# A change to a kernel

A Trainium2 kernel in Tile for eight cores. Each change is traced through the code before it is run; then its result is given, and at the end why.

## The inputs

From the reference program:

~~~python
kernel_name = 'mk_seq_preln_d1_jaxref_r8_f33dcc'
~~~

The reference program's inputs, by name, type and shape, before any split over the cores:

~~~text
L0_attn_X: bfloat16 [1, 2048, 256]
L0_attn_ln_g: bfloat16 [256]
L0_attn_ln_b: bfloat16 [256]
L0_attn_Wq: bfloat16 [256, 256]
L0_attn_bq: bfloat16 [256]
L0_attn_Wk: bfloat16 [256, 256]
L0_attn_bk: bfloat16 [256]
L0_attn_Wv: bfloat16 [256, 256]
L0_attn_bv: bfloat16 [256]
L0_attn_Wo: bfloat16 [256, 256]
L0_attn_bo: bfloat16 [256]
L0_ffn_SU_ug: bfloat16 [256]
L0_ffn_SU_dp: bfloat16 [1024]
L0_ffn_Wscale_ug: bfloat16 [2048]
L0_ffn_Wscale_dp: bfloat16 [256]
L0_ffn_W_up: bfloat16 [1024, 256]
L0_ffn_W_gate: bfloat16 [1024, 256]
L0_ffn_W_down: bfloat16 [256, 1024]
~~~

## The kernel

This version passes the check below.

~~~python
import itertools
import numpy as np
import ml_dtypes
import concourse.bass as bass
from concourse import mybir
dt = mybir.dt
AF = mybir.ActivationFunctionType
ALU = mybir.AluOpType
AX = mybir.AxisListType
BF, F32, I32 = dt.bfloat16, dt.float32, dt.int32
G = [list(range(8))]
NEG = -1.0e9
EPS = 1e-5
MARGIN = 280.0
KEYS = 64
LMAX = 1e30
def _had(n):
    h = np.array([[1.0]], np.float32)
    while h.shape[0] < n:
        h = np.block([[h, h], [h, -h]])
    return h
def _blk(a):
    return a.reshape(2, 128, 256).transpose(1, 0, 2).reshape(128, 512)
_CW = {}
NC0 = 128 * 3 + 2
def _consts():
    p = np.arange(128)
    tri = np.where(p[:, None] > p[None, :], NEG, 0.0)
    hm = np.zeros((128, 2), np.float32)
    for h in range(2):
        hm[32 * h:32 * h + 32, h] = 1.0
    half = np.concatenate([np.eye(128)[:, 64 * (r % 2):64 * (r % 2) + 64] for r in range(8)], 1)
    parts = [
        ("ident", np.eye(128)),
        ("tri", tri),
        ("maskq", np.concatenate([tri.T[:, 0:64]] * 2, 1)),
        ("hm", hm),
        ("maskf", tri.T),
        ("H", _blk(_had(256) / 16.0)),
        ("Hp", _had(128)),
        ("Hn", -_had(128)),
        ("half", half),
    ]
    off = 0
    for n, a in parts:
        _CW[n] = (off, off + a.shape[1])
        off += a.shape[1]
    return np.concatenate([a for _, a in parts], 1).astype(np.float32).astype(ml_dtypes.bfloat16)
def input_shard_spec():
    ax = ("core_a", "core_b", "hbm")
    return {
        "L0_attn_Wq": (None, ax),
        "L0_attn_Wk": (None, ax),
        "L0_attn_Wv": (None, ax),
        "L0_attn_bq": (ax,),
        "L0_attn_bk": (ax,),
        "L0_attn_bv": (ax,),
        "L0_ffn_W_up": (ax, None),
        "L0_ffn_W_gate": (ax, None),
        "L0_ffn_W_down": (ax, None),
        "L0_ffn_Wscale_dp": (ax,),
    }
def kernel(tc, ins, outs):
    nc = tc.nc
    V, A, T, P, SY = nc.vector, nc.scalar, nc.tensor, nc.gpsimd, nc.sync
    I = {k.split("_", 1)[1]: v for k, v in ins.items()}
    out = outs[0]
    cdram = nc.inline_tensor(_consts(), name="consts")
    ncw = cdram.shape[1] - 512
    eng = mybir.EngineType
    with (
        tc.tile_pool(name="sb", bufs=1) as sb,
        tc.tile_pool(name="wk", bufs=2) as wk,
        tc.tile_pool(name="pp", bufs=5) as pp,
        tc.tile_pool(name="psS", bufs=2, space=bass.MemoryType.PSUM) as psS,
        tc.tile_pool(name="psA", bufs=1, space=bass.MemoryType.PSUM) as psA,
        tc.tile_pool(name="psM", bufs=3, space=bass.MemoryType.PSUM) as psM,
    ):
        def m(shape, d, name):
            return psM.tile(shape, d, name=name, tag="m")
        def cc(n, a=None, b=None):
            o, e = _CW[n]
            return cst[:, o + (a or 0): (e if b is None else o + b)]
        def gather(dst, src):
            with tc.collective(replica_groups=G, shared_outs=[dst], sems=1) as cl:
                (r,) = cl.sems
                inc = cl.remote_dma_broadcast_einops(dst, src, remote_sem=r, repeat="R p f -> S p R f")
                cl.wait_inc(r, inc, acquire=[dst])
        xs = sb.tile([128, 2, 256], BF, name="xs")
        xr = I["attn_X"][0].rearrange("(c r j) d -> r c j d", c=4, r=8)
        cst = sb.tile([128, ncw], BF, name="cst")
        gb = sb.tile([128, 2, 2], BF, name="gb")
        wraw = sb.tile([128, 3, 2, 32], BF, name="wraw")
        braw = sb.tile([1, 3, 32], BF, name="braw")
        with tc.manual_schedule(engines={eng.SP, eng.Activation}):
            pid = SY.partition_id()
            for t in range(2):
                SY.dma_start(xs[:, t, :], xr[bass.ds(pid, 1), 2 * t:2 * t + 2].rearrange("r c j d -> (r c) j d"))
            A.dma_start(cst[:, 0:NC0], cdram[:, 0:NC0])
            A.dma_start(gb[:, 0, :], I["attn_ln_g"].rearrange("(k p) -> p k", p=128))
            A.dma_start(gb[:, 1, :], I["attn_ln_b"].rearrange("(k p) -> p k", p=128))
            for i, n in ((1, "k"), (0, "q")):
                A.dma_start(wraw[:, i], I[f"attn_W{n}"].rearrange("(k p) c -> p k c", p=128))
            wsu = sb.tile([128, 2, 1], BF, name="wsu")
            wn = sb.tile([128, 2, 256], BF, name="wn")
            wsd = sb.tile([32, 1], BF, name="wsd")
            wd = sb.tile([32, 1024], BF, name="wd")
            su = sb.tile([128, 2], BF, name="su")
            sd = sb.tile([128, 8], BF, name="sd")
            x4 = sb.tile([64, 4, 256], BF, name="x4")
            bob = sb.tile([64, 256], BF, name="bob")
            wo = sb.tile([128, 2, 256], BF, name="wo")
            wqk = sb.tile([128, 2, 2, 128], BF, name="wqk")
            brow = sb.tile([1, 2, 128], BF, name="brow")
            hs = sb.tile([128, 64], BF, name="hs")
            SY.dma_start(wsu[:], I["ffn_Wscale_ug"].rearrange("(g r p) -> p g r", g=2, r=8)[:, :, bass.ds(pid, 1)])
            SY.dma_start(wn[:, 0, :], I["ffn_W_up"][:, :])
            SY.dma_start(wn[:, 1, :], I["ffn_W_gate"][:, :])
            SY.dma_start(wsd[:], I["ffn_Wscale_dp"].rearrange("(p o) -> p o", o=1))
            SY.dma_start(wd[:], I["ffn_W_down"][:, :])
            for i, n in ((1, "k"), (0, "q"), (2, "v")):
                SY.dma_start(braw[:, i, :], I[f"attn_b{n}"].rearrange("(o c) -> o c", o=1))
            SY.dma_start(cst[:, NC0:ncw], cdram[:, NC0:ncw])
            SY.dma_start(wraw[:, 2], I["attn_Wv"].rearrange("(k p) c -> p k c", p=128))
            SY.dma_start(su[:], I["ffn_SU_ug"].rearrange("(k p) -> p k", p=128))
            SY.dma_start(sd[:], I["ffn_SU_dp"].rearrange("(k p) -> p k", p=128))
            SY.dma_start(bob[:], I["attn_bo"].rearrange("(o d) -> o d", o=1).to_broadcast([64, 256]))
            SY.dma_start(x4[:].unsqueeze(1), xr[bass.ds(pid, 1)].rearrange("r c j d -> j r c d"))
            SY.dma_start(hs[:].unsqueeze(1), cdram[:, ncw:ncw + 512].rearrange("p (r n) -> p r n", r=8)[:, bass.ds(pid, 1), :])
            SY.dma_start(wo[:], I["attn_Wo"].rearrange("(k p) d -> p k d", p=128))
        warm = sb.tile([128, 512], BF, name="warm")
        onesr = sb.tile([1, 128], BF, name="onesr")
        onec = sb.tile([128, 1], BF, name="onec")
        gbf = sb.tile([128, 2, 2], F32, name="gbf")
        bcol = sb.tile([128, 4], F32, name="bcol")
        hmf = sb.tile([128, 2], F32, name="hmf")
        bvb = sb.tile([128, 32], F32, name="bvb")
        nb = sb.tile([128, 2, 256], BF, name="nb")
        xnT = sb.tile([128, 2, 2, 2, 64], BF, name="xnT")
        xa = [sb.tile([128, 8, 2, 64], BF, name=f"xa{c}") for c in range(2)]
        xa23 = sb.tile([128, 8, 2, 2, 64], BF, name="xa23")
        mhalf = sb.tile([128, 1], F32, name="mhalf")
        qT = [sb.tile([128, 512], BF, name=f"qT{c}") for c in range(4)]
        kT = [sb.tile([128, 2, 512], BF, name=f"kT{c}") for c in range(4)]
        va = [sb.tile([128, 4, 2, 32], BF, name=f"va{c}") for c in range(4)]
        cm = [sb.tile([128, 4, 128], BF, name=f"cm{c}") for c in range(4)]
        kz = sb.tile([128, 2, KEYS], BF, name="kz")
        xb = sb.tile([64, 4, 256], F32, name="xb")
        flg = sb.tile([128, 4, 8], F32, name="flg")
        ans = [sb.tile([128, 8, 32], BF, name=f"an{c}") for c in range(4)]
        rcv = [sb.tile([128, 8, 32], BF, name=f"rcv{c}") for c in range(4)]
        flall = sb.tile([128, 8, 2], BF, name="flall")
        wall = sb.tile([128, 8, 768], BF, name="wall")
        oall = [sb.tile([64, 8, 256], BF, name=f"oall{c}") for c in range(4)]
        oal = sb.tile([64, 8, 2, 128], BF, name="oal")
        def tok(c, k):
            return xa[c][:, :, k, :] if c < 2 else xa23[:, :, c - 2, k, :]
        def clear(c):
            P.memset(va[c][:], 0.0)
            P.memset(va[c][:, :, :, 16:17], 1.0)
            P.memset(cm[c][:], 0.0)
        mvs = [sb.tile([128, 2], F32, name=f"mv{t}") for t in range(2)]
        rss = [sb.tile([128, 1], F32, name=f"rs{t}") for t in range(2)]
        def stats(t):
            st = wk.tile([128, 6], F32, name="st")
            V.bn_stats(st[:], xs[:, t, :])
            V.bn_aggr(mvs[t][:], st[:])
            ve = wk.tile([128, 1], F32, name="ve")
            V.tensor_scalar(ve[:], mvs[t][:, 1:2], 1.0 + EPS, EPS * EPS, ALU.mult, ALU.add)
            P.tensor_tensor(rss[t][:], ve[:], mhalf[:], ALU.pow)
        def own(t):
            V.tensor_scalar(nb[:, t, :], xs[:, t, :], mvs[t][:, 0:1], rss[t][:], ALU.subtract, ALU.mult)
            if t == 0:
                V.tensor_copy(gbf[:], gb[:])
            pt = m([128, 2, 2, 64], BF, "pt")
            for k in range(2):
                T.transpose(pt[:, k].rearrange("p c n -> p (c n)"), nb[:, t, 128 * k:128 * k + 128], cc("ident"))
            for k in range(2):
                V.tensor_scalar(xnT[:, t, :, k, :], pt[:, k], gbf[:, 0, k:k + 1], gbf[:, 1, k:k + 1], ALU.mult, ALU.add)
            if t == 0:
                with tc.collective(replica_groups=G, shared_outs=[xa[0][:], xa[1][:]], sems=2) as cl:
                    for c in range(2):
                        inc = cl.remote_dma_broadcast_einops(
                            xa[c][:].rearrange("p R k n -> p R (k n)"), xnT[:, 0, c].rearrange("p k n -> p (k n)"),
                            remote_sem=cl.sems[c], repeat="R p f -> S p R f")
                    for c in range(2):
                        cl.wait_inc(cl.sems[c], inc, acquire=[xa[c][:]])
            else:
                gather(xa23[:].rearrange("p R c k n -> p R (c k n)"), xnT[:, 1].rearrange("p c k n -> p (c k n)"))
        def biases():
            pb_ = m([128, 34], F32, "pbias")
            for i in range(2):
                T.matmul(pb_[:, i:i + 1], lhsT=brow[:, i, :], rhs=onesr[:, 0:1], start=True, stop=True)
            T.matmul(pb_[:, 2:34], lhsT=onesr[:], rhs=braw[:, 2, :], start=True, stop=True)
            V.tensor_copy(bcol[:, 0:1], pb_[:, 0:1])
            V.tensor_scalar(bcol[:, 2:4], hmf[:], pb_[:, 1:2], None, ALU.mult)
            V.tensor_copy(bvb[:], pb_[:, 2:34])
        def proj_k(c):
            pk = m([128, 512], F32, "pk")
            for k in range(2):
                T.matmul(pk[:], lhsT=wqk[:, 1, k, :], rhs=tok(c, k), start=k == 0, stop=k == 1)
            return pk
        def evac_k(c, pk, e=None):
            if c == 0:
                for h in range(2):
                    A.activation(kz[:, h], pk[:, 0:KEYS], AF.Identity, bias=bcol[:, 2 + h:3 + h], scale=hmf[:, h:h + 1])
            for h in range(2):
                if c == 0 or e is A:
                    A.activation(kT[c][:, h], pk[:], AF.Identity, bias=bcol[:, 2 + h:3 + h], scale=hmf[:, h:h + 1])
                else:
                    V.tensor_scalar(kT[c][:, h], pk[:], hmf[:, h:h + 1], bcol[:, 2 + h:3 + h], ALU.mult, ALU.add)
        def proj_q(c):
            pq = m([128, 512], F32, "pq")
            for k in range(2):
                T.matmul(pq[:], lhsT=wqk[:, 0, k, :], rhs=tok(c, k), start=k == 0, stop=k == 1)
            return pq
        def evac_q(c, pq):
            V.tensor_scalar(qT[c][:], pq[:], bcol[:, 0:1], None, ALU.add)
        def proj_max(c):
            mx = wk.tile([128, 4, 2], F32, name="mx")
            pm = m([128, 4, 2, KEYS], F32, "pm")
            for j in range(4):
                first = c == 0 and j == 0
                T.matmul(pm[:, j], lhsT=qT[c][:, 128 * j:128 * j + 128], rhs=kz[:], start=True, stop=not first)
                if first:
                    T.matmul(pm[:, j].rearrange("p h n -> p (h n)"), lhsT=cc("ident"), rhs=cc("maskq"), start=False, stop=True)
            V.tensor_reduce(mx[:], pm[:], axis=AX.X, op=ALU.max)
            set_shift(c, mx)
        def set_shift(c, mx):
            V.tensor_scalar(cm[c][:, :, 0:64].rearrange("p j (h r) -> p j h r", h=2)[:, :, :, 16], mx[:], -1.0, -MARGIN,
                            ALU.mult, ALU.add)
        def proj_shift(c):
            ps = m([128, 4, 128], F32, "ps")
            for j in range(4):
                T.matmul(ps[:, j, :], lhsT=cm[c][:, j, :], rhs=cc("ident"), start=True, stop=True)
            V.tensor_tensor(qT[c][:], ps[:].rearrange("p j n -> p (j n)"), qT[c][:], ALU.add)
        def project(c):
            for i, f in ((0, evac_q), (1, evac_k)):
                p = m([128, 512], F32, "pj")
                for k in range(2):
                    T.matmul(p[:], lhsT=wqk[:, i, k, :], rhs=tok(c, k), start=k == 0, stop=k == 1)
                    if k:
                        f(c, p)
                    yield
            proj_max(c)
            yield
            proj_shift(c)
            yield
            yield from values(c)
        def values(c):
            pv = m([128, 4, 32], F32, "pv")
            for j in range(4):
                for e in range(2):
                    po = pv[64 * e:64 * e + 64, j, :]
                    for k in range(2):
                        T.matmul(po, lhsT=tok(c, k)[:, 2 * j + e, :],
                                 rhs=wraw[:, 2, k, :], start=k == 0, stop=k == 1)
                if j == 1 and c > 1:
                    yield
            V.tensor_tensor(va[c][:, :, :, 0:16], pv[:].rearrange("p j (h r) -> p j h r", h=2),
                            bvb[:].rearrange("p (h r) -> p h r", h=2).unsqueeze(1).to_broadcast([128, 4, 2, 16]), ALU.add)
            yield
        accs, Ss, prs, done = {}, {}, {}, {}
        def span(c, kb):
            return max(0, 128 * (kb - 4 * c))
        def scores(c, kb):
            kc, kj, q0, diag = kb // 4, kb % 4, span(c, kb), kb == 15
            S = Ss[c, kb] = psS.tile([128, 2, 512], F32, name="S", tag="S")
            for h in range(2):
                T.matmul(S[:, h, q0:512], lhsT=kT[kc][:, h, 128 * kj:128 * kj + 128], rhs=qT[c][:, q0:512],
                         start=True, stop=not diag)
                if diag:
                    T.matmul(S[:, h, q0:q0 + 128], lhsT=cc("ident"), rhs=cc("tri"), start=False, stop=True)
        def exps(c, kb):
            q0 = span(c, kb)
            pr = prs[c, kb] = pp.tile([128, 2, 512], BF, name="pr")
            A.activation(pr[:, :, q0:512], Ss.pop((c, kb))[:, :, q0:512], AF.Exp, scale=0.25)
            if 4 * c <= kb < 15:
                P.affine_select(out=pr[:, :, q0:q0 + 128], in_=pr[:, :, q0:q0 + 128], pattern=[[0, 2], [1, 128]],
                                compare_op=ALU.is_ge, fill=zero, base=0, channel_multiplier=-1)
        def av(c, kb):
            kc, kj = kb // 4, kb % 4
            if kb == 0:
                accs[c] = psA.tile([128, 4, 2, 17], F32, name="acc", tag="acc")
                T.matmul(accs[c][:].rearrange("p j h r -> p (j h r)"), lhsT=warm[:, 0:128], rhs=warm[:, 0:136], start=True, stop=True)
            pr = prs.pop((c, kb))
            for j in range(max(0, kb - 4 * c), 4):
                for h in range(2):
                    T.matmul(accs[c][:, j, h, :], lhsT=pr[:, h, 128 * j:128 * j + 128], rhs=va[kc][:, kj, h, 0:17],
                             start=False, stop=True, skip_group_check=True)
            done[c] = done.get(c, 0) + 1
            if done[c] == 4 * c + 4:
                rl = wk.tile([128, 4, 2], F32, name="rl")
                V.reciprocal(rl[:], accs[c][:, :, :, 16])
                for e in range(2):
                    V.tensor_tensor(ans[c][:].rearrange("p (j e) (h r) -> p j e h r", e=2, h=2)[:, :, e], accs[c][:, :, :, 0:16],
                                    rl[:].unsqueeze(3).to_broadcast([128, 4, 2, 16]), ALU.mult)
                V.tensor_scalar(flg[:, c].rearrange("p (s h) -> p s h", h=2), accs[c][:, :, :, 16], LMAX, None, ALU.is_le)
                send(c)
        def send(c):
            with tc.collective(replica_groups=G, shared_outs=[rcv[c][:]], sems=1) as cl:
                (r,) = cl.sems
                inc = cl.remote_dma_broadcast_einops(rcv[c][:], ans[c][:], remote_sem=r, rearrange="R p S f -> S p R f")
                cl.wait_inc(r, inc, acquire=[rcv[c][:]])
        def share_flags():
            fl = wk.tile([128, 2], BF, name="fl")
            V.tensor_reduce(fl[:, 0:1], flg[:].rearrange("p c s -> p (c s)"), axis=AX.X, op=ALU.min)
            V.tensor_copy(fl[:, 1:2], fl[:, 0:1])
            gather(flall[:], fl[:])
        wsuf = sb.tile([128, 2, 1], F32, name="wsuf")
        suf = sb.tile([128, 2], F32, name="suf")
        wdf = sb.tile([32, 1], F32, name="wdf")
        wsc = sb.tile([128, 2, 256], BF, name="wsc")
        wds = sb.tile([32, 1024], BF, name="wds")
        wT = sb.tile([128, 2, 256], BF, name="wT")
        wdt = sb.tile([128, 8, 32], BF, name="wdt")
        mine = sb.tile([128, 768], BF, name="mine")
        def prep_scale():
            A.copy(wsuf[:], wsu[:])
            for g in range(2):
                A.activation(wsc[:, g, :], wn[:, g, :], AF.Copy, scale=wsuf[:, g, :])
            A.mul(wdf[:], wsd[:], 1.0 / 32)
            A.activation(wds[:], wd[:], AF.Copy, scale=wdf[:])
        def prep_up():
            pw = m([128, 2, 2, 128], BF, "pw")
            for k in range(2):
                for g in range(2):
                    T.transpose(pw[:, k, g, :], wsc[:, g, 128 * k:128 * k + 128], cc("ident"))
            V.tensor_copy(wT[:], pw[:].rearrange("p k g n -> p k (g n)"))
        def prep_down():
            pd = m([128, 8, 32], BF, "pd")
            for j in range(8):
                T.transpose(pd[:, j, :], wds[:, 128 * j:128 * j + 128], cc("ident")[0:32, 0:32])
            V.tensor_copy(wdt[:], pd[:])
        def prep_hup():
            ph1 = m([128, 2, 256], F32, "ph1")
            for k in range(2):
                for j in range(2):
                    T.matmul(ph1[:, k, :], lhsT=cc("H", 256 * j + 128 * k, 256 * j + 128 * k + 128), rhs=wT[:, j, :],
                             start=j == 0, stop=j == 1)
            for k in range(2):
                V.tensor_scalar(mine[:, 256 * k:256 * k + 256], ph1[:, k, :], suf[:, k:k + 1], None, ALU.mult)
        def prep_hdown(ph, lo, hi):
            h8 = _had(8)
            for i in range(lo, hi):
                for j in range(8):
                    T.matmul(ph[:, i, :], lhsT=cc("Hp" if h8[i, j] > 0 else "Hn"), rhs=wdt[:, j, :],
                             start=j == 0, stop=j == 7)
            if hi == 8:
                V.tensor_tensor(mine[:, 512:768].rearrange("p (i o) -> p i o", i=8), ph[:],
                                sd[:].unsqueeze(2).to_broadcast([128, 8, 32]), ALU.mult)
        def gate_up(dst, c0, lo, hi, u):
            for i in range(lo, hi):
                for k in range(2):
                    T.matmul(dst[:, i - lo, :], lhsT=wall[:, i, 256 * k + c0:256 * k + c0 + 128], rhs=u[:, k, :],
                             start=k == 0, stop=k == 1)
        def down(po, zs, lo, hi):
            for i in range(lo, hi):
                T.matmul(po[:], lhsT=zs[:, i - lo, :], rhs=wall[:, :, 512 + 32 * i:544 + 32 * i], start=i == 0, stop=i == 7)
        def tail(c, last):
            hot = heat if last else (lambda n: None)
            hot(6)
            pa = m([128, 2, 64], F32, "pa")
            for k in range(2):
                T.matmul(pa[:, k, :], lhsT=rcv[c][:, 4 * k:4 * k + 4, :].rearrange("p r f -> p (r f)"), rhs=hs[:],
                         start=True, stop=True)
            aT = wk.tile([128, 2, 64], BF, name="aT")
            V.tensor_copy(aT[:], pa[:])
            yield
            hot(1)
            px = m([64, 256], F32, "px")
            for k in range(2):
                T.matmul(px[:], lhsT=aT[:, k, :], rhs=wo[:, k, :], start=k == 0, stop=k == 1)
            x2 = wk.tile([64, 256], F32, name="x2")
            V.tensor_tensor(x2[:], px[:], xb[:, c, :], ALU.add)
            st = wk.tile([64, 6], F32, name="st2")
            V.bn_stats(st[:], x2[:])
            mv = wk.tile([64, 2], F32, name="mv2")
            V.bn_aggr(mv[:], st[:])
            rs = wk.tile([64, 1], F32, name="rs2")
            ve = wk.tile([64, 1], F32, name="ve2")
            V.tensor_scalar(ve[:], mv[:, 1:2], EPS, None, ALU.add)
            yield
            yield
            P.tensor_tensor(rs[:], ve[:], mhalf[0:64, :], ALU.pow)
            if last:
                share_flags()
            yield
            n = wk.tile([64, 256], BF, name="n")
            V.tensor_scalar(n[:], x2[:], mv[:, 0:1], rs[:], ALU.subtract, ALU.mult)
            yield
            hot(6)
            pn = m([128, 2, 64], BF, "pn")
            for k in range(2):
                T.transpose(pn[:, k, :], n[:, 128 * k:128 * k + 128], cc("ident")[0:64, 0:64])
            u = wk.tile([128, 2, 64], BF, name="u")
            V.tensor_copy(u[:], pn[:])
            yield
            if last:
                pgs = [psS.tile([128, 4, 64], F32, name=f"pgl{f}", tag="S") for f in range(2)]
                pus = [m([128, 4, 64], F32, f"pul{f}") for f in range(2)]
                sil = [wk.tile([128, 4, 64], BF, name=f"sil{f}") for f in range(2)]
                z = [wk.tile([128, 4, 64], BF, name=f"zl{f}") for f in range(2)]
                for f in range(2):
                    gate_up(pgs[f], 128, 4 * f, 4 * f + 4, u)
                    A.activation(sil[f][:], pgs[f][:], AF.Silu)
                for f in range(2):
                    gate_up(pus[f], 0, 4 * f, 4 * f + 4, u)
                hot(2)
                for f in range(2):
                    V.tensor_tensor(z[f][:], sil[f][:], pus[f][:], ALU.mult)
                osl = [wk.tile([64, 128], BF, name=f"osl{f}") for f in range(2)]
                pol = [psS.tile([64, 128], F32, name=f"pol{f}", tag="S") for f in range(2)]
                for f in range(2):
                    for i in range(8):
                        T.matmul(pol[f][:], lhsT=z[i // 4][:, i % 4, :], rhs=wall[:, 4 * f:4 * f + 4, 512 + 32 * i:544 + 32 * i],
                                 start=i == 0, stop=i == 7)
                    V.tensor_tensor(osl[f][:], pol[f][:], x2[:, 128 * f:128 * f + 128], ALU.add)
                with tc.collective(replica_groups=G, shared_outs=[oal[:]], sems=2) as cl:
                    for f in range(2):
                        inc = cl.remote_dma_broadcast_einops(oal[:, :, f, :], osl[f][:], remote_sem=cl.sems[f], repeat="R p f -> S p R f")
                    for f in range(2):
                        cl.wait_inc(cl.sems[f], inc, acquire=[oal[:, :, f, :]])
                SY.dma_start(out[0, 512 * c:512 * c + 512].rearrange("(r j) d -> j r d", r=8), oal[:].rearrange("p r f d -> p r (f d)"))
                return
            pg = m([128, 8, 64], F32, "pg")
            gate_up(pg[:, 0:4], 128, 0, 4, u)
            yield
            gate_up(pg[:, 4:8], 128, 4, 8, u)
            yield
            th = wk.tile([128, 8, 64], F32, name="th")
            A.activation(th[:], pg[:], AF.Tanh, scale=0.5)
            pup = m([128, 8, 64], F32, "pup")
            gate_up(pup[:, 0:4], 0, 0, 4, u)
            yield
            z1 = wk.tile([128, 8, 64], F32, name="z1")
            V.scalar_tensor_tensor(z1[:], th[:], 1.0, pg[:], ALU.add, ALU.mult)
            gate_up(pup[:, 4:8], 0, 4, 8, u)
            yield
            z = wk.tile([128, 8, 64], BF, name="z")
            V.scalar_tensor_tensor(z[:], z1[:], 0.5, pup[:], ALU.mult, ALU.mult)
            yield
            po = m([64, 256], F32, "po")
            for i in range(0, 8, 2):
                down(po, z[:, i:i + 2], i, i + 2)
                if i < 6:
                    yield
            os_ = wk.tile([64, 256], BF, name="os")
            V.tensor_tensor(os_[:], po[:], x2[:], ALU.add)
            yield
            yield
            gather(oall[c][:], os_[:])
            SY.dma_start(out[0, 512 * c:512 * c + 512].rearrange("(r j) d -> j r d", r=8), oall[c][:])
            yield
        def fallback():
            for c in range(4):
                evac_q(c, proj_q(c))
                part = wk.tile([128, 4, 2, 4], F32, name="part")
                V.memset(part[:], NEG)
                for j in range(4):
                    for b in range(c + 1):
                        w = 512 if b < c else 128 * (j + 1)
                        for h in range(2):
                            pm = m([128, 512], F32, "pmf")
                            T.matmul(pm[:, 0:w], lhsT=qT[c][:, 128 * j:128 * j + 128], rhs=kT[b][:, h, 0:w],
                                     start=True, stop=b < c)
                            if b == c:
                                T.matmul(pm[:, w - 128:w], lhsT=cc("ident"), rhs=cc("maskf"), start=False, stop=True)
                            V.tensor_reduce(part[:, j, h, b:b + 1], pm[:, 0:w], axis=AX.X, op=ALU.max)
                mx = wk.tile([128, 4, 2], F32, name="mx")
                V.tensor_reduce(mx[:], part[:], axis=AX.X, op=ALU.max)
                set_shift(c, mx)
                proj_shift(c)
            for c in range(4):
                done[c] = 0
                for kb in range(4 * c + 4):
                    scores(c, kb)
                    exps(c, kb)
                    av(c, kb)
                run(tail(c, False))
        def run(*gs):
            for _ in itertools.chain(*gs):
                pass
        def heat(n):
            w = psA.tile([128, 512], F32, name="heat", tag="acc")
            for _ in range(n):
                T.matmul(w[:], lhsT=warm[:, 0:128], rhs=warm[:], start=True, stop=True)
        zero = P.to_reg(0.0)
        with tc.manual_schedule(engines={eng.PE, eng.Activation, eng.DVE, eng.Pool}):
            V.memset(warm[:], 0.0)
            V.memset(wqk[:], 0.0)
            V.memset(brow[:], 0.0)
            V.memset(brow[:, 1, 0:64].rearrange("o (g r) -> o g r", r=32)[:, :, 16:17], 1.0)
            P.memset(mhalf[:], -0.5)
            P.memset(onesr[:], 1.0)
            P.memset(onec[:], 1.0)
            clear(0)
            heat(12)
            stats(0)
            stats(1)
            for i in (1, 0):
                A.copy(wqk[:, i, :, 0:64].rearrange("p k (h r) -> p k h r", h=2)[:, :, :, 0:16],
                       wraw[:, i].rearrange("p k (h r) -> p k h r", h=2))
            prep_scale()
            own(0)
            heat(2)
            V.tensor_copy(hmf[:], cc("hm"))
            own(1)
            prep_up()
            for i in (1, 0):
                V.tensor_copy(brow[:, i, 0:64].rearrange("o (h r) -> o h r", h=2)[:, :, 0:16],
                              braw[:, i, :].rearrange("o (h r) -> o h r", h=2))
            biases()
            P.tensor_copy(suf[:], su[:])
            clear(1)
            prep_down()
            q0 = proj_q(0)
            evac_q(0, q0)
            evac_k(0, proj_k(0))
            kq1 = psS.tile([128, 2, 512], F32, name="kq1", tag="S")
            for i in range(2):
                for k in range(2):
                    T.matmul(kq1[:, i, :], lhsT=wqk[:, 1 - i, k, :], rhs=tok(1, k), start=k == 0, stop=k == 1)
            evac_k(1, kq1[:, 0, :], A)
            proj_max(0)
            run(values(0))
            ph = m([128, 8, 32], F32, "ph")
            prep_hdown(ph, 0, 3)
            proj_shift(0)
            prep_hdown(ph, 3, 6)
            evac_q(1, kq1[:, 1, :])
            clear(2)
            clear(3)
            P.tensor_tensor(xb[:], x4[:], bob[:].unsqueeze(1).to_broadcast([64, 4, 256]), ALU.add)
            steps = [(c, kb) for c in range(4) for kb in range(4 * c + 4)]
            fill = {n: [] for n in range(len(steps))}
            def put(g, *at):
                for n in at:
                    fill[n].append(g)
            def spread(g, n, lo, hi):
                put(g, *[lo + (hi - lo) * i // n for i in range(n)])
            def each(f, *a):
                f(*a)
                yield
            put(each(proj_max, 1), 0)
            put(each(proj_shift, 1), 1)
            put(values(1), 2)
            put(each(prep_hdown, ph, 6, 8), 2)
            put(each(prep_hup), 3)
            put(each(gather, wall[:], mine[:]), 4)
            spread(project(2), 8, 3, 11)
            spread(tail(0, False), 17, 9, 25)
            spread(project(3), 8, 11, 21)
            spread(tail(1, False), 17, 18, 32)
            spread(tail(2, False), 16, 29, 40)
            scores(*steps[0])
            late = []
            for n, (c, kb) in enumerate(steps):
                if n + 1 < len(steps):
                    scores(*steps[n + 1])
                exps(c, kb)
                for q in [q for q in late if n - q >= (2 if steps[q][1] >= 4 * steps[q][0] or steps[q][1] == 0 else 1)]:
                    av(*steps[q])
                    late.remove(q)
                late.append(n)
                for g in fill[n]:
                    next(g, None)
            for q in late:
                av(*steps[q])
            run(*[g for n in fill for g in fill[n]], tail(3, True))
            f1 = wk.tile([128, 1], BF, name="f1")
            V.tensor_reduce(f1[:], flall[:, :, 0], axis=AX.X, op=ALU.min)
            pfl = m([1, 1], F32, "pfl")
            T.matmul(pfl[:], lhsT=f1[:], rhs=onec[:], start=True, stop=True)
            fi = wk.tile([1, 1], I32, name="fi")
            V.tensor_scalar(fi[:], pfl[:], 127.5, None, ALU.is_lt)
        bad = nc.values_load(fi[0:1, 0:1], min_val=0, max_val=1)
        with tc.If(bad > 0):
            fallback()
~~~

## The check

Each version is built for the chip and then run in the instruction-level simulator with its race detector on. The run must end, and the outputs must be finite and agree with the reference within bounds. A version can fail by a data race, a semaphore race, a deadlock, NaN or inf, wrong values, a read of memory that it has not written, or a refusal by the build. The simulator fills memory that was never written with NaN and refuses most reads of bytes that still belong to an earlier tile. Tile gives a tile its slot at its first write; tiles of one tag take their slots in the order in which the code first writes them, while other ready work may be reordered; a deadlock over slots is found when the kernel is built. The race detector takes semaphore waits and drains, with what follows from them, as order. Queue order serves between TensorE's matmuls and transposes, except in the row-tile case below; on another engine it does not order a compute instruction's write after an earlier compute instruction's read, whatever the distance. It also counts as data races, when nothing orders them, two engines on one PSUM bank and 32-partition quadrant, reads included; two matmuls from different row tiles of one tiling mode into one bank and quadrant; and two Pool instructions in which different Q7 cores both read or both write the same 16 partitions, the cores being counted from each operand's start partition. A wait on an engine's compute instruction covers its earlier compute instructions. Most reads of SBUF or PSUM bytes last written under another tensor's name are refused, padding included.

## Change 1, to the kernel above

~~~diff
--- before.py
+++ after.py
@@ -13,6 +13,7 @@
 EPS = 1e-5
 MARGIN = 280.0
 KEYS = 64
+PACE = 220
 LMAX = 1e30
 def _had(n):
     h = np.array([[1.0]], np.float32)
@@ -107,8 +108,8 @@
             wd = sb.tile([32, 1024], BF, name="wd")
             su = sb.tile([128, 2], BF, name="su")
             sd = sb.tile([128, 8], BF, name="sd")
-            x4 = sb.tile([64, 4, 256], BF, name="x4")
-            bob = sb.tile([64, 256], BF, name="bob")
+            x4 = sb.tile([64, 2, 256], BF, name="x4")
+            bob = sb.tile([128, 256], BF, name="bob")
             wo = sb.tile([128, 2, 256], BF, name="wo")
             wqk = sb.tile([128, 2, 2, 128], BF, name="wqk")
             brow = sb.tile([1, 2, 128], BF, name="brow")
@@ -124,8 +125,8 @@
             SY.dma_start(wraw[:, 2], I["attn_Wv"].rearrange("(k p) c -> p k c", p=128))
             SY.dma_start(su[:], I["ffn_SU_ug"].rearrange("(k p) -> p k", p=128))
             SY.dma_start(sd[:], I["ffn_SU_dp"].rearrange("(k p) -> p k", p=128))
-            SY.dma_start(bob[:], I["attn_bo"].rearrange("(o d) -> o d", o=1).to_broadcast([64, 256]))
-            SY.dma_start(x4[:].unsqueeze(1), xr[bass.ds(pid, 1)].rearrange("r c j d -> j r c d"))
+            SY.dma_start(bob[:], I["attn_bo"].rearrange("(o d) -> o d", o=1).to_broadcast([128, 256]))
+            SY.dma_start(x4[:].unsqueeze(1), xr[bass.ds(pid, 1), 2:4].rearrange("r c j d -> j r c d"))
             SY.dma_start(hs[:].unsqueeze(1), cdram[:, ncw:ncw + 512].rearrange("p (r n) -> p r n", r=8)[:, bass.ds(pid, 1), :])
             SY.dma_start(wo[:], I["attn_Wo"].rearrange("(k p) d -> p k d", p=128))
         warm = sb.tile([128, 512], BF, name="warm")
@@ -145,13 +146,14 @@
         va = [sb.tile([128, 4, 2, 32], BF, name=f"va{c}") for c in range(4)]
         cm = [sb.tile([128, 4, 128], BF, name=f"cm{c}") for c in range(4)]
         kz = sb.tile([128, 2, KEYS], BF, name="kz")
-        xb = sb.tile([64, 4, 256], F32, name="xb")
+        xb01 = sb.tile([128, 256], F32, name="xb01")
+        xb = sb.tile([64, 2, 256], F32, name="xb")
         flg = sb.tile([128, 4, 8], F32, name="flg")
         ans = [sb.tile([128, 8, 32], BF, name=f"an{c}") for c in range(4)]
         rcv = [sb.tile([128, 8, 32], BF, name=f"rcv{c}") for c in range(4)]
         flall = sb.tile([128, 8, 2], BF, name="flall")
         wall = sb.tile([128, 8, 768], BF, name="wall")
-        oall = [sb.tile([64, 8, 256], BF, name=f"oall{c}") for c in range(4)]
+        oall = {c: sb.tile([128 if c == 0 else 64, 8, 256], BF, name=f"oall{c}") for c in (0, 2, 3)}
         oal = sb.tile([64, 8, 2, 128], BF, name="oal")
         def tok(c, k):
             return xa[c][:, :, k, :] if c < 2 else xa23[:, :, c - 2, k, :]
@@ -236,30 +238,31 @@
             V.tensor_tensor(qT[c][:], ps[:].rearrange("p j n -> p (j n)"), qT[c][:], ALU.add)
         def project(c):
             for i, f in ((0, evac_q), (1, evac_k)):
-                p = m([128, 512], F32, "pj")
                 for k in range(2):
+                    yield 262, 0
+                    if k == 0:
+                        p = m([128, 512], F32, "pj")
                     T.matmul(p[:], lhsT=wqk[:, i, k, :], rhs=tok(c, k), start=k == 0, stop=k == 1)
                     if k:
                         f(c, p)
-                    yield
+            yield 270, 0
             proj_max(c)
-            yield
+            yield 270, 2
             proj_shift(c)
-            yield
             yield from values(c)
         def values(c):
-            pv = m([128, 4, 32], F32, "pv")
             for j in range(4):
+                if j % 2 == 0:
+                    yield 210, 0
+                if j == 0:
+                    pv = m([128, 4, 32], F32, "pv")
                 for e in range(2):
                     po = pv[64 * e:64 * e + 64, j, :]
                     for k in range(2):
                         T.matmul(po, lhsT=tok(c, k)[:, 2 * j + e, :],
                                  rhs=wraw[:, 2, k, :], start=k == 0, stop=k == 1)
-                if j == 1 and c > 1:
-                    yield
             V.tensor_tensor(va[c][:, :, :, 0:16], pv[:].rearrange("p j (h r) -> p j h r", h=2),
                             bvb[:].rearrange("p (h r) -> p h r", h=2).unsqueeze(1).to_broadcast([128, 4, 2, 16]), ALU.add)
-            yield
         accs, Ss, prs, done = {}, {}, {}, {}
         def span(c, kb):
             return max(0, 128 * (kb - 4 * c))
@@ -357,50 +360,53 @@
         def down(po, zs, lo, hi):
             for i in range(lo, hi):
                 T.matmul(po[:], lhsT=zs[:, i - lo, :], rhs=wall[:, :, 512 + 32 * i:544 + 32 * i], start=i == 0, stop=i == 7)
-        def tail(c, last):
+        def tail(cs, last):
+            nt, c = 64 * len(cs), cs[0]
             hot = heat if last else (lambda n: None)
+            res = xb01[:] if c == 0 else xb[:, c - 2, :]
+            yield 70 * len(cs), 0
             hot(6)
-            pa = m([128, 2, 64], F32, "pa")
-            for k in range(2):
-                T.matmul(pa[:, k, :], lhsT=rcv[c][:, 4 * k:4 * k + 4, :].rearrange("p r f -> p (r f)"), rhs=hs[:],
-                         start=True, stop=True)
-            aT = wk.tile([128, 2, 64], BF, name="aT")
+            pa = m([128, 2, nt], F32, "pa")
+            for k in range(2):
+                for e, ce in enumerate(cs):
+                    T.matmul(pa[:, k, 64 * e:64 * e + 64], lhsT=rcv[ce][:, 4 * k:4 * k + 4, :].rearrange("p r f -> p (r f)"),
+                             rhs=hs[:], start=True, stop=True)
+            aT = wk.tile([128, 2, nt], BF, name="aT")
             V.tensor_copy(aT[:], pa[:])
-            yield
+            yield 262, 1
             hot(1)
-            px = m([64, 256], F32, "px")
+            px = m([nt, 256], F32, "px")
             for k in range(2):
                 T.matmul(px[:], lhsT=aT[:, k, :], rhs=wo[:, k, :], start=k == 0, stop=k == 1)
-            x2 = wk.tile([64, 256], F32, name="x2")
-            V.tensor_tensor(x2[:], px[:], xb[:, c, :], ALU.add)
-            st = wk.tile([64, 6], F32, name="st2")
+            x2 = wk.tile([nt, 256], F32, name="x2")
+            V.tensor_tensor(x2[:], px[:], res, ALU.add)
+            st = wk.tile([nt, 6], F32, name="st2")
             V.bn_stats(st[:], x2[:])
-            mv = wk.tile([64, 2], F32, name="mv2")
+            mv = wk.tile([nt, 2], F32, name="mv2")
             V.bn_aggr(mv[:], st[:])
-            rs = wk.tile([64, 1], F32, name="rs2")
-            ve = wk.tile([64, 1], F32, name="ve2")
+            rs = wk.tile([nt, 1], F32, name="rs2")
+            ve = wk.tile([nt, 1], F32, name="ve2")
             V.tensor_scalar(ve[:], mv[:, 1:2], EPS, None, ALU.add)
-            yield
-            yield
-            P.tensor_tensor(rs[:], ve[:], mhalf[0:64, :], ALU.pow)
+            yield 0, 2
+            P.tensor_tensor(rs[:], ve[:], mhalf[0:nt, :], ALU.pow)
             if last:
                 share_flags()
-            yield
-            n = wk.tile([64, 256], BF, name="n")
+            yield 0, 1
+            n = wk.tile([nt, 256], BF, name="n")
             V.tensor_scalar(n[:], x2[:], mv[:, 0:1], rs[:], ALU.subtract, ALU.mult)
-            yield
+            yield 70 * len(cs), 1
             hot(6)
-            pn = m([128, 2, 64], BF, "pn")
-            for k in range(2):
-                T.transpose(pn[:, k, :], n[:, 128 * k:128 * k + 128], cc("ident")[0:64, 0:64])
-            u = wk.tile([128, 2, 64], BF, name="u")
+            pn = m([128, 2, nt], BF, "pn")
+            for k in range(2):
+                T.transpose(pn[:, k, :], n[:, 128 * k:128 * k + 128], cc("ident")[0:nt, 0:nt])
+            u = wk.tile([128, 2, nt], BF, name="u")
             V.tensor_copy(u[:], pn[:])
-            yield
             if last:
                 pgs = [psS.tile([128, 4, 64], F32, name=f"pgl{f}", tag="S") for f in range(2)]
                 pus = [m([128, 4, 64], F32, f"pul{f}") for f in range(2)]
                 sil = [wk.tile([128, 4, 64], BF, name=f"sil{f}") for f in range(2)]
                 z = [wk.tile([128, 4, 64], BF, name=f"zl{f}") for f in range(2)]
+                yield 0, 0
                 for f in range(2):
                     gate_up(pgs[f], 128, 4 * f, 4 * f + 4, u)
                     A.activation(sil[f][:], pgs[f][:], AF.Silu)
@@ -423,35 +429,38 @@
                         cl.wait_inc(cl.sems[f], inc, acquire=[oal[:, :, f, :]])
                 SY.dma_start(out[0, 512 * c:512 * c + 512].rearrange("(r j) d -> j r d", r=8), oal[:].rearrange("p r f d -> p r (f d)"))
                 return
-            pg = m([128, 8, 64], F32, "pg")
-            gate_up(pg[:, 0:4], 128, 0, 4, u)
-            yield
-            gate_up(pg[:, 4:8], 128, 4, 8, u)
-            yield
-            th = wk.tile([128, 8, 64], F32, name="th")
-            A.activation(th[:], pg[:], AF.Tanh, scale=0.5)
-            pup = m([128, 8, 64], F32, "pup")
-            gate_up(pup[:, 0:4], 0, 0, 4, u)
-            yield
-            z1 = wk.tile([128, 8, 64], F32, name="z1")
-            V.scalar_tensor_tensor(z1[:], th[:], 1.0, pg[:], ALU.add, ALU.mult)
-            gate_up(pup[:, 4:8], 0, 4, 8, u)
-            yield
-            z = wk.tile([128, 8, 64], BF, name="z")
-            V.scalar_tensor_tensor(z[:], z1[:], 0.5, pup[:], ALU.mult, ALU.mult)
-            yield
-            po = m([64, 256], F32, "po")
+            z = wk.tile([128, 8, nt], BF, name="z")
+            R = len(cs)
+            w = 8 // R
+            for r in range(R):
+                i0 = w * r
+                yield 270, 1 - r
+                pg = m([128, w, nt], F32, "pg")
+                gate_up(pg[:, 0:w // 2], 128, i0, i0 + w // 2, u)
+                yield 270, 0
+                gate_up(pg[:, w // 2:w], 128, i0 + w // 2, i0 + w, u)
+                yield 270, 1
+                th = wk.tile([128, w, nt], F32, name="th")
+                A.activation(th[:], pg[:], AF.Tanh, scale=0.5)
+                pup = m([128, w, nt], F32, "pup")
+                gate_up(pup[:, 0:w // 2], 0, i0, i0 + w // 2, u)
+                yield 270, 0
+                z1 = wk.tile([128, w, nt], F32, name="z1")
+                V.scalar_tensor_tensor(z1[:], th[:], 1.0, pg[:], ALU.add, ALU.mult)
+                gate_up(pup[:, w // 2:w], 0, i0 + w // 2, i0 + w, u)
+                yield 0, 1
+                V.scalar_tensor_tensor(z[:, i0:i0 + w, :], z1[:], 0.5, pup[:], ALU.mult, ALU.mult)
             for i in range(0, 8, 2):
+                yield 262, int(i == 0)
+                if i == 0:
+                    po = m([nt, 256], F32, "po")
                 down(po, z[:, i:i + 2], i, i + 2)
-                if i < 6:
-                    yield
-            os_ = wk.tile([64, 256], BF, name="os")
+            os_ = wk.tile([nt, 256], BF, name="os")
             V.tensor_tensor(os_[:], po[:], x2[:], ALU.add)
-            yield
-            yield
+            yield 0, 1
             gather(oall[c][:], os_[:])
-            SY.dma_start(out[0, 512 * c:512 * c + 512].rearrange("(r j) d -> j r d", r=8), oall[c][:])
-            yield
+            for e, ce in enumerate(cs):
+                SY.dma_start(out[0, 512 * ce:512 * ce + 512].rearrange("(r j) d -> j r d", r=8), oall[c][64 * e:64 * e + 64])
         def fallback():
             for c in range(4):
                 evac_q(c, proj_q(c))
@@ -477,7 +486,8 @@
                     scores(c, kb)
                     exps(c, kb)
                     av(c, kb)
-                run(tail(c, False))
+                if c:
+                    run(tail([0, 1] if c == 1 else [c], False))
         def run(*gs):
             for _ in itertools.chain(*gs):
                 pass
@@ -531,30 +541,28 @@
             evac_q(1, kq1[:, 1, :])
             clear(2)
             clear(3)
-            P.tensor_tensor(xb[:], x4[:], bob[:].unsqueeze(1).to_broadcast([64, 4, 256]), ALU.add)
+            P.tensor_tensor(xb01[:], xs[:, 0, :], bob[:], ALU.add)
+            P.tensor_tensor(xb[:], x4[:], bob[0:64].unsqueeze(1).to_broadcast([64, 2, 256]), ALU.add)
             steps = [(c, kb) for c in range(4) for kb in range(4 * c + 4)]
-            fill = {n: [] for n in range(len(steps))}
-            def put(g, *at):
-                for n in at:
-                    fill[n].append(g)
-            def spread(g, n, lo, hi):
-                put(g, *[lo + (hi - lo) * i // n for i in range(n)])
-            def each(f, *a):
+            def unit(f, cost, *a):
+                yield cost, 0
                 f(*a)
-                yield
-            put(each(proj_max, 1), 0)
-            put(each(proj_shift, 1), 1)
-            put(values(1), 2)
-            put(each(prep_hdown, ph, 6, 8), 2)
-            put(each(prep_hup), 3)
-            put(each(gather, wall[:], mine[:]), 4)
-            spread(project(2), 8, 3, 11)
-            spread(tail(0, False), 17, 9, 25)
-            spread(project(3), 8, 11, 21)
-            spread(tail(1, False), 17, 18, 32)
-            spread(tail(2, False), 16, 29, 40)
+            chains = [
+                [0, 2, unit(proj_max, 270, 1)],
+                [1, 2, unit(proj_shift, 270, 1)],
+                [2, 3, values(1)],
+                [2, 5, unit(prep_hdown, 400, ph, 6, 8)],
+                [3, 6, unit(prep_hup, 530)],
+                [7, 7, unit(gather, 0, wall[:], mine[:])],
+                [3, 7, project(2)],
+                [11, 18, project(3)],
+                [16, 33, tail([0, 1], False)],
+                [28, 40, tail([2], False)],
+            ]
+            nxt = {id(g): next(g[2]) for g in chains}
             scores(*steps[0])
             late = []
+            room = 0
             for n, (c, kb) in enumerate(steps):
                 if n + 1 < len(steps):
                     scores(*steps[n + 1])
@@ -563,11 +571,21 @@
                     av(*steps[q])
                     late.remove(q)
                 late.append(n)
-                for g in fill[n]:
-                    next(g, None)
+                room = min(room, 0) + 0.35 * (512 - span(c, kb)) + PACE
+                for g in chains:
+                    while nxt[id(g)] is not None and n >= g[0]:
+                        cost, gap = nxt[id(g)]
+                        if gap:
+                            g[0] = max(g[0], n + gap) if g[0] <= n else g[0]
+                            nxt[id(g)] = (cost, 0)
+                            continue
+                        if cost and room < cost / 2 and n < g[1]:
+                            break
+                        room -= cost
+                        nxt[id(g)] = next(g[2], None)
             for q in late:
                 av(*steps[q])
-            run(*[g for n in fill for g in fill[n]], tail(3, True))
+            run(*[g[2] for g in chains], tail([3], True))
             f1 = wk.tile([128, 1], BF, name="f1")
             V.tensor_reduce(f1[:], flall[:, :, 0], axis=AX.X, op=ALU.min)
             pfl = m([1, 1], F32, "pfl")
~~~

### Trace

1. Hunks, in order.
 - `PACE = 220`: a Python constant for the dispatch loop.
 - `x4` becomes `[64, 2, 256]`, loaded from `xr[..., 2:4]`; `bob` becomes `[128, 256]` by broadcast.
 - New `xb01 [128, 256]` F32; `xb` becomes `[64, 2, 256]`; `oall` becomes a dict over 0, 2, 3, with 128 partitions for 0.
 - `project` and `values` yield `(cost, gap)` before each piece and take their `m` tiles after the yield.
 - `tail(cs, last)` handles one or two chunks, `nt` = 64 or 128 tokens; the FFN runs in `R` rounds of `w = 8 // R` blocks.
 - `fallback` calls `tail([0, 1])` at c = 1.
 - Two Pool adds fill `xb01` and `xb`; a budgeted chain list replaces `fill`/`spread`; the final `run` drains the chains.

2. Residual rows. `xs[:, 0, :]` is loaded from chunks 0 and 1 as `(r c) j d`, so partition 64e + j is token j of chunk e. `pa[:, k, 64 * e:64 * e + 64]` puts chunk e in columns 64e onward, and these become partitions 64e + j of `px`. Does anything overwrite `xs` before the Pool add? `own` writes `nb`, not `xs`. The add reads all 128 partitions of `bob`, now broadcast to 128. Rows agree.

3. Chunks 2 and 3. `x4` holds slices 2 and 3; `res = xb[:, c - 2, :]` gives index 0 for c = 2 and 1 for c = 3. `bob[0:64].unsqueeze(1).to_broadcast([64, 2, 256])` matches `xb`. Both Pool adds start every operand at partition 0, so each Q7 core keeps its own 16 partitions, and no operand is in PSUM.

4. Shapes at nt = 128. `pa [128, 2, 128]` F32 is 1 KiB; `px` and `po` are 1 KiB; `pg` and `pup` are `[128, 4, 128]`, exactly 2 KiB; `pn` is 512 B. Each fits one bank, and PSUM stays at 4 + 1 + 3 banks. With R = 2, w = 4, round 1 has i0 = 4: `gate_up(pg[:, 0:2], 128, 4, 6, u)` then `gate_up(pg[:, 2:4], 128, 6, 8, u)`; `i - lo` is 0 and 1. `z[:, 4:8]` is written. With R = 1, w = 8 and nt = 64, the old layout returns. All eight blocks of `z` are written before `down` reads them.

5. Written bits. The four `pa` matmuls all have `start=True` into disjoint columns; the Trainium skill's PSUM page says such a start clears bits of the bank, not data, and nothing accumulates there afterwards. In `gate_up` each k pair closes before the next block starts. `po` accumulates over four pieces with its only start at i = 0, alone in its bank. Sums survive.

6. Question: can four `m` tiles be live in three slots, given that PE order is fixed? The loop has to be run. Increments: 399.2 for full spans, then 354.4, 309.6, 264.8 on the tail of each c. Before n = 0 only `ph` is live.
 - n = 0: `proj_max(1)`. n = 1: `proj_shift(1)`. n = 2: room 309.6, first half of `values(1)`; room 99.6 < 105 and 2 < 3, so it stops. Live: `ph`, `pv`.
 - n = 3: the second half closes `pv`, room 54.8; the others break. n = 4: `prep_hdown` closes `ph`. n = 5: `prep_hup`, room -131.6. n = 6: room 267.6, first `pj`.
 - n = 7: the `wall` gather, then `project(2)` past its deadline runs through `proj_max`; one tile at a time. Gap 2 sets g[0] = 9.
 - n = 9: `proj_shift(2)` and both halves of `values(2)`.
 Peak so far is `ph`, `pv` or one `pj` plus a transient: at most two.

7. Middle and last trips. Room at n = 11 is -18.8, so `project(3)` starts at n = 12 with `pj`, continues at 13 and 14, `proj_max` at 15, `proj_shift` and half of `values` at 17, the rest at 18. `tail([0, 1])` does `pa` at 16, `px` at 19, pow at 21, `n` at 22, `pn` at 23, `pg` at 24 and 25, `pup` at 26 and 27, `z` and the second `pg` at 28. `tail([2])` does `pa` at 28 beside that `pg`: two. Its `px` needs room 131, and 129.2 is left at 29, 30 and 31; it runs at 32 after `z` has read `pup`. At 33 the deadline issues all four `down` pieces; the gather follows at 34. `tail([2])` takes `pg` at 37 and `pup` at 39, and the final `run` completes it. No point needs a fourth slot.

8. Does each chain precede its consumers? `scores` for (1, 0) are issued at n = 3, after the shift at 1. Those for (2, 0) are issued at n = 11, after the shift at 9; those for (3, 0) at n = 23, after 17. `va[1]` is complete at n = 3, before step 8 uses it. `mine` is complete at n = 5, before the gather at 7; `gate_up` reads `wall` from 24.

9. Are `rcv[0]` and `rcv[1]` received in program order before n = 16? The last `av` of c = 1 is step 11, a diagonal one that becomes due at n = 13, where `send(1)` is made. Chunk 2 ends at step 23, due at 25, before `tail([2])` at 28. `wait_inc(..., acquire=[rcv[c][:]])` orders the reads.

10. Generator protocol. A gap sets `g[0]` to n + gap and leaves the `while`; round 1 has gap 0. A finished chain gives `None`. In `run(values(0))` the closing `V.tensor_tensor` now follows the last yield, but exhausting the generator executes it. Loop termination holds.

11. `wk` slots, two per tag: `x2` of `[0, 1]` lives from 19 to 33 and that of `[2]` from 32; the third comes only after both chains. `z` has two users in the chains, and the last tail uses `zl0`/`zl1`. `th` and `z1` die within one round. Smaller tiles read only the partitions they wrote. SBUF: `oall` drops 4 KiB a partition, `x4` 1 KiB, and `xb` with `xb01` another 1 KiB, against about 3 KiB more in `wk`.

12. Output. `gather(oall[0][:], os_[:])` carries 128 rows, as the `xa23` gather does; then `oall[c][64 * e:64 * e + 64]` goes to rows 512·ce + 64r + j, which is chunk ce. Keys 0, 2, 3 cover every `cs[0]`.

13. Fallback. `send(0)` and `send(1)` both happen before `tail([0, 1])` at c = 1; yields are ignored; the pieces take at most `pg` and `pup` together. The collectives stay in the same order on all cores because the schedule is Python arithmetic without the core id.

14. Weighing. No fault was found. The riskiest new access is the overlapped use of the three `m` slots by two tails, closed by the walk in step 7 where `room < cost / 2` keeps `px` of chunk 2 back until 32. Next is the merged residual, closed by the `(r c) j d` load. The forecast is a pass.

Verdict before the run: it passes the check (chance of passing: 90 in 100).

### Result

The version passed the check.

## Why change 1 passed

A near version produced NaN or inf:

~~~text
concourse.bass_interp.WorkerFailure: Worker process crashed during simulation: 1 (exit code 1), 3 (exit code 1), 4 (exit code 1), 5 (exit code 1), 7 (exit code 1), 8 (exit code 1)
Worker 1 raised bass_rust.NonfiniteError: dt.float32@S_642_set:[[1024, 128], [1, 1024]]_acted has 2 nonfinite elements, 0.00152587890625%
(The other workers' errors are in this exception's `raised`, and on stderr.)
~~~

From that version to this one:

~~~diff
--- before.py
+++ after.py
@@ -239,7 +239,8 @@
         def project(c):
             for i, f in ((0, evac_q), (1, evac_k)):
-                p = m([128, 512], F32, "pj")
                 for k in range(2):
                     yield 262, 0
+                    if k == 0:
+                        p = m([128, 512], F32, "pj")
                     T.matmul(p[:], lhsT=wqk[:, i, k, :], rhs=tok(c, k), start=k == 0, stop=k == 1)
                     if k:
@@ -251,8 +252,9 @@
             yield from values(c)
         def values(c):
-            pv = m([128, 4, 32], F32, "pv")
             for j in range(4):
                 if j % 2 == 0:
                     yield 210, 0
+                if j == 0:
+                    pv = m([128, 4, 32], F32, "pv")
                 for e in range(2):
                     po = pv[64 * e:64 * e + 64, j, :]
@@ -433,6 +435,6 @@
             for r in range(R):
                 i0 = w * r
+                yield 270, 1 - r
                 pg = m([128, w, nt], F32, "pg")
-                yield 270, 1 - r
                 gate_up(pg[:, 0:w // 2], 128, i0, i0 + w // 2, u)
                 yield 270, 0
@@ -449,7 +451,8 @@
                 yield 0, 1
                 V.scalar_tensor_tensor(z[:, i0:i0 + w, :], z1[:], 0.5, pup[:], ALU.mult, ALU.mult)
-            po = m([nt, 256], F32, "po")
             for i in range(0, 8, 2):
                 yield 262, int(i == 0)
+                if i == 0:
+                    po = m([nt, 256], F32, "po")
                 down(po, z[:, i:i + 2], i, i + 2)
             os_ = wk.tile([nt, 256], BF, name="os")
@@ -552,6 +555,6 @@
                 [3, 6, unit(prep_hup, 530)],
                 [7, 7, unit(gather, 0, wall[:], mine[:])],
-                [3, 10, project(2)],
-                [11, 22, project(3)],
+                [3, 7, project(2)],
+                [11, 18, project(3)],
                 [16, 33, tail([0, 1], False)],
                 [28, 40, tail([2], False)],
~~~

The deciding place is `proj_shift(2)`, which must be issued before `scores` of (2, 0) reads `qT[2]`. That read is step 12, issued at the top of n = 11. A forced deadline does not bypass `yield 270, 2`, so the shift runs two steps after `proj_max`. With `[3, 7, project(2)]` the rest through `proj_max` is forced at n = 7, `g[0]` becomes 9, and the shift comes at 9.

In the near version the line reads `[3, 10, project(2)]`. The same budget leaves -124.8 at n = 7, runs the last `pj` matmul at 8 and `proj_max` at 9. The gap sets 11, where the shift follows the scores already issued. They therefore use `qT[2]` without the term of `-1.0` times the maximum less `MARGIN`, so `AF.Exp` with `scale=0.25` can overflow. The message fits: a full 1024-column `S` tile, 2 of 131072 values nonfinite in the activation. It names no chunk, but by the count only the scores of (2, 0) precede their shift: those of (2, 1) are issued at n = 12. Tile keeps code order for the read and the later write, so no race was to be expected.

The moved `m` calls do not alter slot order, since a slot is taken at first write. In the near version the looser deadline of `project(3)` still puts its shift at 18, before n = 23 (not run alone). The deciding rule comes from the code.

On a chip. No chip run of this version is shown, and a pass in the simulator leaves that open.

The trace in hindsight. The forecast was right. Step 8 decided it: "Those for (2, 0) are issued at n = 11, after the shift at 9" is the margin the near version lost, and the rooms behind it in steps 6 and 7 recount to the same numbers. Step 14 named the three `m` slots and the merged residual as the main risks, while the near run broke at the shift; step 8 had closed that place without the deadline's part in it. The pass settles the doubts over the `m` slots, the 128-token tail and the output rows in the simulator. The run does not show whether step 13's fallback branch was taken.

To carry over. When a dispatcher with budgets, deadlines and forced gaps replaces fixed positions, add the gap to the deadline and check that the last producer still precedes the loop line that issues its consumer one step ahead.
